# Tail of the last batch: the SiLU, the output projection, the residual add and the final stores, with their PSUM banks and semaphores

A Trainium2 kernel in raw Bass, reviewed for correctness before it was run.

## The reference

~~~python
import numpy as np
import jax
import jax.numpy as jnp
def _softmax(x, axis=-1):
    return jax.nn.softmax(x, axis=axis)
def _gelu(x):
    return jax.nn.gelu(x, approximate=True)
def _silu(x):
    return jax.nn.silu(x)
def _sigmoid(x):
    return jax.nn.sigmoid(x)
def _layernorm(x, axis=-1, eps=1e-05):
    m = jnp.mean(x, axis=axis, keepdims=True)
    v = jnp.var(x, axis=axis, keepdims=True)
    return (x - m) / jnp.sqrt(v + eps)
def _scatter_add(tgt, idx, src, axis=0):
    return tgt.at[idx].add(src)
def _segment_sum(src, seg, n):
    return jax.ops.segment_sum(src, seg, n)
kernel_name = 'mk_cond_seq_d1_seqx_r4_3995c1'
def setup_inputs(seed: int=0):
    np.random.seed(seed)
    _w = jnp.asarray
    def _rec_inputs():
        import jax
        import jax.numpy as jnp
        _rk = jax.random.key(seed)
        x = 7.22e-05 + 1 * jax.random.normal(jax.random.fold_in(_rk, 1), (8, 512, 256), jnp.float32)
        _lenS = 512 - jax.random.randint(jax.random.fold_in(_rk, 7), (8,), 0, max(1, 512 // 4) + 1, jnp.int32)
        _lenS2 = 512 - jax.random.randint(jax.random.fold_in(_rk, 8), (8,), 0, max(1, 512 // 4) + 1, jnp.int32)
        cond_2048 = 0.00386106 + 1.00199 * jax.random.normal(jax.random.fold_in(_rk, 11), (8, 512), jnp.float32)
        _validS = jnp.arange(512)[None, :] < _lenS[:, None]
        _validS2 = jnp.arange(512)[None, :] < _lenS2[:, None]
        _causal = jnp.tril(jnp.ones((512, 512), dtype=bool))
        mask_BxS_ff1 = jnp.where(jnp.ones((8, 512), dtype=bool), 1.0, 0.0).astype(jnp.float32)
        return (x, cond_2048, mask_BxS_ff1)
    x, cond_2048, mask_BxS_ff1 = _rec_inputs()
    def _L0_cond_setup():
        import jax, jax.numpy as jnp
        import numpy as np
        B, T, D, H, TE = (8, 256, 256, 16, 512)
        LN_EPS = 1e-05
        def layer_norm(x, w, b):
            m = jnp.mean(x, axis=-1, keepdims=True)
            v = jnp.var(x, axis=-1, keepdims=True)
            return (x - m) / jnp.sqrt(v + LN_EPS) * w + b
        key = jax.random.key(seed)
        ks = jax.random.split(key, 8)
        s = lambda k, sh: jax.random.normal(k, sh, jnp.float32) * 0.02
        return dict(x=jax.random.normal(ks[0], (B, T, D), jnp.float32), emb=jax.random.normal(ks[1], (B, TE), jnp.float32), src_mask=jnp.ones((B, T), jnp.float32), norm_w=jnp.ones((D,), jnp.float32), norm_b=jnp.zeros((D,), jnp.float32), q_w=s(ks[2], (D, D)), q_b=jnp.zeros((D,), jnp.float32), k_w=s(ks[3], (D, D)), k_b=jnp.zeros((D,), jnp.float32), v_w=s(ks[4], (D, D)), v_b=jnp.zeros((D,), jnp.float32), emb_w=s(ks[5], (TE, 2 * D)), emb_b=jnp.zeros((2 * D,), jnp.float32), sb_norm_w=jnp.ones((D,), jnp.float32), sb_norm_b=jnp.zeros((D,), jnp.float32), out_w=s(ks[6], (D, D)), out_b=jnp.zeros((D,), jnp.float32))
    _L0_cond_all = _L0_cond_setup()
    _L0_cond_in = {k: v for k, v in _L0_cond_all.items() if k in ('norm_w', 'norm_b', 'q_w', 'q_b', 'k_w', 'k_b', 'v_w', 'v_b', 'emb_w', 'emb_b', 'sb_norm_w', 'sb_norm_b', 'out_w', 'out_b')}
    del _L0_cond_all
    return {'x': x, 'cond_2048': cond_2048, 'mask_BxS_ff1': mask_BxS_ff1, 'L0_cond_norm_w': _L0_cond_in['norm_w'], 'L0_cond_norm_b': _L0_cond_in['norm_b'], 'L0_cond_q_w': _L0_cond_in['q_w'], 'L0_cond_q_b': _L0_cond_in['q_b'], 'L0_cond_k_w': _L0_cond_in['k_w'], 'L0_cond_k_b': _L0_cond_in['k_b'], 'L0_cond_v_w': _L0_cond_in['v_w'], 'L0_cond_v_b': _L0_cond_in['v_b'], 'L0_cond_emb_w': _L0_cond_in['emb_w'], 'L0_cond_emb_b': _L0_cond_in['emb_b'], 'L0_cond_sb_norm_w': _L0_cond_in['sb_norm_w'], 'L0_cond_sb_norm_b': _L0_cond_in['sb_norm_b'], 'L0_cond_out_w': _L0_cond_in['out_w'], 'L0_cond_out_b': _L0_cond_in['out_b']}
def reference(x, cond_2048, mask_BxS_ff1, L0_cond_norm_w, L0_cond_norm_b, L0_cond_q_w, L0_cond_q_b, L0_cond_k_w, L0_cond_k_b, L0_cond_v_w, L0_cond_v_b, L0_cond_emb_w, L0_cond_emb_b, L0_cond_sb_norm_w, L0_cond_sb_norm_b, L0_cond_out_w, L0_cond_out_b):
    import jax
    import jax.numpy as jnp
    def _L0_cond_ref(x, emb, src_mask, norm_w, norm_b, q_w, q_b, k_w, k_b, v_w, v_b, emb_w, emb_b, sb_norm_w, sb_norm_b, out_w, out_b):
        import jax, jax.numpy as jnp
        import numpy as np
        B, T, D, H, TE = (8, 256, 256, 16, 512)
        LN_EPS = 1e-05
        def layer_norm(x, w, b):
            m = jnp.mean(x, axis=-1, keepdims=True)
            v = jnp.var(x, axis=-1, keepdims=True)
            return (x - m) / jnp.sqrt(v + LN_EPS) * w + b
        Bx, Tx, Dx = x.shape
        xn = layer_norm(x, norm_w, norm_b)
        q = (xn @ q_w + q_b).reshape(Bx, Tx, H, -1)
        k = (xn @ k_w + k_b).reshape(Bx, Tx, H, -1)
        att = jnp.einsum('bnhl,bmhl->bnmh', q, k)
        mask = src_mask.reshape(Bx, 1, Tx, 1)
        att = att + (1.0 - mask) * -1000000.0
        att = jax.nn.softmax(att, axis=2)
        v = ((xn @ v_w + v_b) * src_mask[:, :, None]).reshape(Bx, Tx, H, -1)
        y = jnp.einsum('bnmh,bmhl->bnhl', att, v).reshape(Bx, Tx, Dx)
        e = jax.nn.silu(emb) @ emb_w + emb_b
        scale, shift = jnp.split(e[:, None, :], 2, axis=2)
        h = layer_norm(y, sb_norm_w, sb_norm_b) * (1.0 + scale) + shift
        h = jax.nn.silu(h) @ out_w + out_b
        return x + h
    x = _L0_cond_ref(x, cond_2048, mask_BxS_ff1, L0_cond_norm_w, L0_cond_norm_b, L0_cond_q_w, L0_cond_q_b, L0_cond_k_w, L0_cond_k_b, L0_cond_v_w, L0_cond_v_b, L0_cond_emb_w, L0_cond_emb_b, L0_cond_sb_norm_w, L0_cond_sb_norm_b, L0_cond_out_w, L0_cond_out_b)
    return x
_drawn_inputs = setup_inputs
def setup_inputs(seed=0):
    import zlib
    import numpy as np
    out = dict(_drawn_inputs(seed))
    spreads = {'L0_cond_norm_w': (1.0, 0.6),
     'L0_cond_norm_b': (0.0, 0.272),
     'L0_cond_q_b': (0.0, 0.8),
     'L0_cond_k_b': (0.0, 2.0),
     'L0_cond_v_b': (0.0, 0.1),
     'L0_cond_emb_b': (0.0, 0.1),
     'L0_cond_sb_norm_w': (1.0, 0.2),
     'L0_cond_sb_norm_b': (0.0, 0.364),
     'L0_cond_out_b': (0.0, 0.1)}
    factors = {'L0_cond_q_w': 2.667}
    for name, (base, spread) in spreads.items():
        noise = np.random.default_rng([zlib.crc32(name.encode()), seed]).standard_normal(out[name].shape)
        drawn = base * np.exp(spread * noise) if base else spread * noise
        out[name] = jnp.asarray(drawn.astype(out[name].dtype))
    for name, factor in factors.items():
        out[name] = (out[name] * factor).astype(out[name].dtype)
    return out
~~~

## The kernel before

This version passed the check below.

Parts that the change does not touch are left out, as marked.

~~~python
from contextlib import ExitStack
import concourse.bass as bass
from concourse import mybir
F32 = mybir.dt.float32
BF16 = mybir.dt.bfloat16
ALU = mybir.AluOpType
ACT = mybir.ActivationFunctionType
AXIS_X = mybir.AxisListType.X
P = 128
B, T, D = 8, 512, 256
HEADS = 16
HD = D // HEADS
TE = 512
EPS = 1e-5
MASKED = 1000000.0
CH = T // P
KD = D // P
KE = TE // P
GH = 4
NG = HEADS // GH
GC = GH * HD
STEPS = NG * CH
UNITS = STEPS * GH
MAX_LEAD = 6
PAIRS = GH // 2
P_SLOTS = 4
ST_BANKS = 2
PARTS = 3
COPIES = PARTS + 1
HALF = P // 2
ROWS_PROD = 3 * HD
ROWS_MX = PARTS + ROWS_PROD
ROW_MAX = ROWS_MX
ROWS_ALL = HALF + ROWS_MX
VW = 32
X_DMAS = 2
QK_DMAS = 2 * KD + 2
V_DMAS = 2
EMB_DMAS = 9
OWN_DMAS = 6
REST_DMAS = 4
TWO_ONES = 1.0 + 0x3F80 / 2 ** 23
A, Z, AZ = (0,), (1,), (0, 1)
JOBS = {
# ... lines 45 to 50 left out
FIRST_JOBS = {1: ("xturn", 0, 1, AZ), 2: ("xturn", 1, 1, AZ), 3: ("proj", 0, 1, AZ), 5: ("vproj", 0, 1, AZ),
              6: ("proj", 1, 1, AZ), 7: ("vproj", 1, 1, AZ), 8: ("proj", 2, 1, AZ)}
SIDE = {1: ("yturn", 3, -1), 5: ("yturn", 0, 0), 7: ("hturn", 0, -1), 9: ("yturn", 1, 0),
        11: ("hturn", 1, -1), 13: ("yturn", 2, 0)}
LAST_JOBS = {0: ("proj", 3, 0, AZ), 9: ("outp", 0, -1, A), 10: ("outp", 0, -1, Z), 11: ("outp", 1, -1, A),
             12: ("outp", 1, -1, Z)}
LAST_SIDE = {1: ("yturn", 3, -1), 5: ("yturn", 0, 0), 6: ("hturn", 0, -1), 7: ("hturn", 1, -1),
             9: ("yturn", 1, 0), 13: ("yturn", 2, 0)}
LAST_LATE = {(1, 2): ("proj", 3, 0), (7, 2): ("hturn", 0, -1), (8, 2): ("hturn", 1, -1)}
WIDE_STEP = 11
TURNS = {2: 1, 6: 2, 10: 3, 14: 4}
TURN_OF = {3: 2, 0: 6, 1: 10, 2: 14}
LATE = {(1, 2): ("proj", 3, 0), (6, 1): ("proj", 0, 1), (8, 2): ("hturn", 0, -1), (10, 1): ("proj", 1, 1),
        (12, 2): ("hturn", 1, -1), (14, 1): ("proj", 2, 1)}
LATE_FIRST = {(11, 0): ("proj", 1, 1), (14, 1): ("proj", 2, 1)}
X_STAT = {(10, 2): (0,), (11, 0): (1,), (11, 2): (2,), (12, 0): (3,), (13, 0): (4,)}
Y_STAT = {(2, 2): (0,), (3, 0): (1,), (3, 2): (2,), (4, 0): (3, 4)}
X_STAT_FIRST = 5
TURN_STEP = 8
EMBEDDING = {13: (0,), 14: (1, 2), 15: (3,)}
EMBEDDING_LOADS = (0, 1, 2, 3, 5, 6, 7, 9, 10)
WARM_FIRST = {2: 5, 8: 4}
WARM_MASK = 12
WARM_MAX = {(0, 0): 3, (0, 1): 3, (1, 0): 3, (1, 1): 3, (2, 0): 3, (2, 1): 3, (3, 0): 3, (3, 1): 6,
            (4, 0): 3, (4, 1): 3, (5, 0): 3, (6, 0): 3}
WARM_LAST = 18
WARM_TAIL = 5
# ... lines 78 to 96 left out
def turn_at(b, step):
# ... lines 98 to 100 left out
    return i % NG, b + i // NG
def exists(batch):
    return not isinstance(batch, int) or 0 <= batch < B
def job_exists(kind, b, db):
# ... lines 105 to 114 left out
def attention_layer(nc, x, cond, mask, norm_w, norm_b, q_w, q_b, k_w, k_b, v_w, v_b,
                    emb_w, emb_b, sb_w, sb_b, out_w, out_b, out):
    with ExitStack() as ctx:
        def sb(name, shape, dt=F32):
            return ctx.enter_context(nc.sbuf_tensor(name, shape, dt))
        def psum(name, shape, dt=F32):
            return ctx.enter_context(nc.psum_tensor(name, shape, dt))
        def sem(name):
            return ctx.enter_context(nc.semaphore(name))
# ... lines 124 to 171 left out
        v_rows = sb("v_rows", [P, CH, HEADS, VW])
        probs = sb("probs", [P, P_SLOTS, GH, T])
        y_t = sb("y_t", [P, T])
        y_recip = sb("y_recip", [P, CH, GH])
        y = sb("y", [P, CH, D])
        y_stats = sb("y_stats", [P, CH, 6])
        y_mv = sb("y_mv", [P, CH, 2])
        y_last_stats = sb("y_last_stats", [P, CH, 2, 6])
        y_negmean = sb("y_negmean", [P, CH])
        y_vareps = sb("y_vareps", [P, CH])
        y_rstd = sb("y_rstd", [P, CH])
        y_norm = sb("y_norm", [P, CH, D])
        h_tanh = sb("h_tanh", [P, KD, T])
        h_lin = sb("h_lin", [P, KD, T])
        h_t = sb("h_t", [P, KD, T])
        x_res = sb("x_res", [P, CH, D])
        out_sb = sb("out_sb", [P, CH, D])
        st_ps = [psum(f"st_ps{i}", [P, T]) for i in range(ST_BANKS)]
        mx_ps = [psum(f"mx_ps{i}", [P, 2, T]) for i in range(PAIRS)]
        pv_ps = psum("pv_ps", [P, T])
        job_ps = psum("job_ps", [P, T])
        qk_dram = nc.dram_tensor("qk_dram", (NG, COPIES, HD, 2 * GH, T), BF16, kind="Internal").ap()
        mask_dram = nc.dram_tensor("mask_dram", (B, PARTS, T), BF16, kind="Internal").ap()
        x_loaded = sem("x_loaded")
        res_loaded = sem("res_loaded")
        cond_loaded = sem("cond_loaded")
        mask_loaded = sem("mask_loaded")
        norm_loaded = sem("norm_loaded")
        qk_loaded = sem("qk_loaded")
        v_loaded = sem("v_loaded")
        mask_saved = sem("mask_saved")
# ... lines 203 to 212 left out
        tanh_ready = sem("tanh_ready")
        mask_turned = sem("mask_turned")
        mask_col_ready = sem("mask_col_ready")
        silu_ready = sem("silu_ready")
        cond_turned = sem("cond_turned")
        cond_ready = sem("cond_ready")
        emb_ready = sem("emb_ready")
        emb_loaded = sem("emb_loaded")
        maskp_ready = sem("maskp_ready")
        setup_chain = sem("setup_chain")
        pool_chain = sem("pool_chain")
        split_chain = sem("split_chain")
        setup_done = sem("setup_done")
        last_norm = [sem(f"last_norm{i}") for i in range(2)]
        last_turned = sem("last_turned")
        last_tanh = sem("last_tanh")
        last_lin = sem("last_lin")
        last_h = sem("last_h")
        max_ready = sem("max_ready")
        st_ready = sem("st_ready")
        pv_done = sem("pv_done")
        turned = {k: sem(f"{k}_done") for k in ("proj", "yturn", "cturn", "xturn", "hturn", "outp", "vproj")}
        max_done = sem("max_done")
        exp_done = sem("exp_done")
        full_ready = sem("full_ready")
        part0_ready = sem("part0_ready")
        rest_ready = sem("rest_ready")
        part1_ready = sem("part1_ready")
        part2_ready = sem("part2_ready")
        max_split = sem("max_split")
        xt_ready = sem("xt_ready")
        v_plain_ready = sem("v_plain_ready")
        v_biased_ready = sem("v_biased_ready")
        v_ready = sem("v_ready")
# ... lines 247 to 265 left out
        out_dram = out.rearrange("b (c p) f -> b p c f", p=P)
        def batch_of(view, batch):
            return view[bass.ds(batch, 1)].rearrange("a p c f -> (a p) c f")
        def emptied(kind, i, batch):
# ... lines 270 to 285 left out
            for back in range(t - 1, t - STEPS, -1):
                if isinstance(b, int) and b == 0 and back < 0:
                    return None
                job = job_at(b, back)
                if job and 1 in job[3]:
                    return emptied(*job[0:3])
            return None
        def run(engine, body, stop=B - 1):
            for b in (-1, 0, 1):
                body(b)
            with engine.Fori(2, stop) as b:
                body(b)
            for b in range(stop, B + 1):
                body(b)
        last_ps = [[mx_ps[i][:, k, :] for k in range(KD)] for i in range(2)]
        last_out = [job_ps, st_ps[1]]
        wide_ps = [st_ps[0][:, :], st_ps[1][:, :], mx_ps[1][:, 0, :], mx_ps[1][:, 1, :]]
        def st_bank(b, t, h):
            return wide_ps[h] if wide(b, t) else st_ps[h % ST_BANKS][:, :]
        def in_prologue(batch, i):
            return isinstance(batch, int) and batch == 0 and i < NG - 1
        def last_body(b):
            return isinstance(b, int) and b == B
        def copies(i, side, own, rest):
            heads = slice(side * GH + PAIRS * own, side * GH + PAIRS * (own + 1))
            of = qk_dram[i, rest:rest + PARTS, :, heads, :].rearrange("s l h t -> l s (h t)")
            return of if side == 0 else of[:, ::-1]
        def fill_rows(engine, i, half, own):
            at = HALF * half + PARTS
            heads = slice(PAIRS * own, PAIRS * (own + 1))
            filled = own_filled[i] if half == own else rest_filled[i]
# ... lines 317 to 330 left out
        def _(pe):
# ... lines 332 to 338 left out
            for c in range(CH):
                mm = pe.transpose(st_ps[0][:, c * B:(c + 1) * B], mask_in[:, c * P:(c + 1) * P], ident[0:B, 0:B])
            mm.then_inc(mask_turned, 1)
            keep_warm(pv_ps, WARM_MASK)
            def turn_cond():
                pe.wait_ge(silu_ready, 1)
                for k in range(KE):
                    mm = pe.transpose(st_ps[1][:, k * B:(k + 1) * B], cond_silu[:, k * P:(k + 1) * P], ident[0:B, 0:B])
                mm.then_inc(cond_turned, 1)
            def embedding(m):
                if m == 0:
# ... lines 350 to 352 left out
                for k in range(KE):
                    mm = pe.matmul(job_ps[:, m * B:(m + 1) * B], w_e[:, k, m * P:(m + 1) * P], cond_t[:, k, :],
                                   start=(k == 0), stop=(k == KE - 1))
                mm.then_inc(emb_ready, 1)
            def max_quad(b, t):
                ahead = t + MAX_LEAD
# ... lines 359 to 386 left out
            def max_turn(b, t):
# ... lines 388 to 390 left out
                pe.wait_ge(max_done, PAIRS * CH * (NG * d + i + 1))
                pe.transpose(mx_ps[1][0:GH * CH, 0, 0:P], negmax[:, i % 2, :], ident[:, :]).then_inc(turned["cturn"], 1)
            def st_unit(b, t, h):
                if not exists(b):
# ... lines 395 to 412 left out
            def pv_step(b, t):
# ... lines 414 to 421 left out
                for h in range(GH):
                    mm = pe.matmul(pv_ps[VW * h:VW * (h + 1), :], v_rows[:, c, g * GH + h, :], probs[:, t % P_SLOTS, h, :],
                                   start=(c == 0), stop=(c == CH - 1), tile_position=(0, VW * h), skip_group_check=True)
                mm.then_inc(pv_done, 1)
            def last_rows():
                keep_warm(st_ps[0], WARM_LAST)
                for half in range(2):
                    pe.wait_ge(last_norm[half], 2)
                    for k in range(KD):
                        for c in range(2):
                            mm = pe.transpose(last_ps[half][k][:, c * P:(c + 1) * P],
                                              y_norm[:, 2 * half + c, k * P:(k + 1) * P], ident[:, :])
                        mm.then_inc(last_turned, 1)
                keep_warm(st_ps[0], WARM_TAIL)
                for half in range(2):
                    pe.wait_ge(last_h, half + 1)
                    for c in range(2):
                        tok = (2 * half + c) * P
                        for k in range(KD):
                            mm = pe.matmul(last_out[half][:, c * D:(c + 1) * D], h_t[:, k, tok:tok + P], w_o[:, k, :],
                                           start=(k == 0), stop=(k == KD - 1))
                    mm.then_inc(turned["outp"], 1)
            def job(t, b):
                if not job_at(b, t):
                    return
                kind, i, d, halves = job_at(b, t)
                ps, freed = job_bank(kind, i, b), bank_freed(t, b)
                if freed:
                    wait(pe, *freed)
                if isinstance(b, int) and b == 1 and t == 0:
                    pe.wait_ge(setup_chain, 6 + 2 * KD)
                if kind == "proj":
                    if isinstance(d, int) and d == 0 and i == 0:
                        pe.wait_ge(qk_loaded, QK_DMAS * 16)
                    pe.wait_ge(xt_ready, KD * (d + 1))
                    for k in halves:
                        mm = pe.matmul(ps, w_qk[:, k, i, :], x_norm_t[:, k, :], start=(k == 0), stop=(k == KD - 1))
# ... lines 459 to 471 left out
                else:
                    pe.wait_ge(h_ready, KD * (d + 1))
                    for c in halves:
                        tok = (2 * i + c) * P
# ... lines 476 to 478 left out
                if 1 in halves:
                    mm.then_inc(turned[kind], 1)
            def side(t, b):
                if not side_at(b, t):
# ... lines 483 to 499 left out
                else:
                    pe.wait_ge(y_norm_ready, CH * (d + 1))
                    for c in range(CH):
                        mm = pe.transpose(ps[:, c * P:(c + 1) * P], y_norm[:, c, i * P:(i + 1) * P], ident[:, :])
                mm.then_inc(turned[kind], 1)
            def body(b):
                for t in range(STEPS):
# ... lines 507 to 530 left out
        def _(act):
# ... lines 532 to 542 left out
            def read_job(b, t, half):
# ... lines 544 to 547 left out
                if kind == "proj" and half == 1:
# ... lines 549 to 553 left out
                    act.activation(qk_parts[:, 0, :], ps, ACT.Identity,
                                   bias=qkb_col[:, i:i + 1]).then_inc(part0_ready, 1)
                elif half == 1:
                    return
                elif kind == "proj":
                    act.wait_ge(turned["proj"], NG * d + i + 1)
                    wait(act, rest_ready, NG * d + i)
                    act.activation(qk_full[:, :], ps, ACT.Identity, bias=qkb_col[:, i:i + 1]).then_inc(full_ready, 1)
                elif kind == "xturn":
                    act.wait_ge(turned["xturn"], KD * d + i + 1)
                    wait(act, turned["proj"], NG * d)
                    act.activation(x_norm_t[:, i, :], ps, ACT.Identity, bias=nb_col[:, i:i + 1],
                                   scale=nw_col[:, i:i + 1]).then_inc(xt_ready, 1)
                elif kind == "vproj":
                    act.wait_ge(turned["vproj"], 2 * d + i + 1)
                    wait(act, v_biased_ready, NG * d)
                    act.copy(v_plain[:, 2 * i:2 * i + 2, :], ps.rearrange("p (c f) -> p c f", f=D)
                             ).then_inc(v_plain_ready, 1)
            def read_side(b, t, half):
# ... lines 573 to 575 left out
                if half == 0:
                    act.wait_ge(turned["hturn"], KD * d + i + 1)
                    act.wait_ge(mod_ready, d + 1)
                    wait(act, h_ready, KD * d)
                    act.activation(h_lin[:, i, :], mx_ps[0][:, 0, :], ACT.Identity, bias=mod_now[:, 1, i:i + 1],
                                   scale=mod_now[:, 0, i:i + 1]).then_inc(h_lin_ready, 1)
                else:
                    act.wait_ge(h_lin_ready, KD * d + i + 1)
                    act.activation(h_tanh[:, i, :], h_lin[:, i, :], ACT.Tanh).then_inc(h_tanh_ready, 1)
            def fill_half(i):
                if i == 0:
# ... lines 587 to 603 left out
            def yt_copy(b, t):
# ... lines 605 to 608 left out
                act.wait_ge(pv_done, STEPS * b + CH * (g + 1))
                wait(act, turned["yturn"], NG * b + g)
                act.copy(y_t[:, :], pv_ps[:, :]).then_inc(yt_ready, 1)
            def body(b):
                for t in range(STEPS):
                    exp_unit(b, t, 0)
                    exp_unit(b, t, 1)
                    read_job(b, t - 1, 1)
                    read_side(b, t - 1, 1)
                    if t % CH == 0:
                        yt_copy(b, t)
                    if isinstance(b, int) and b == 0 and t in EMBEDDING_LOADS:
                        load_embedding(EMBEDDING_LOADS.index(t))
                    exp_unit(b, t, 2)
                    exp_unit(b, t, 3)
                    read_job(b, t, 0)
                    read_side(b, t, 0)
                if isinstance(b, int) and b == -1:
                    place_first_max()
                if last_body(b):
                    last_rows()
            def last_rows():
                act.wait_ge(mod_ready, B)
                act.wait_ge(h_ready, KD * (B - 1))
                for half in range(2):
                    at = half * 2 * P
                    for k in range(KD):
                        act.wait_ge(last_turned, KD * half + k + 1)
                        if k == 1:
                            act.wait_ge(last_lin, KD * half + 1)
                        act.activation(h_tanh[:, k, at:at + 2 * P], last_ps[half][k][:, 0:2 * P], ACT.Tanh,
                                       bias=mod_now[:, 1, k:k + 1], scale=mod_now[:, 0, k:k + 1]).then_inc(last_tanh, 1)
            run(act, body)
        @block.vector
        def _(dve):
            dve.memset(warm_in[:, :].bitcast(F32), 0.0).then_inc(warm_ready, 1)
            dve.memset(k_rows[0:HALF + P // 4, 0:NG // 2, :, :].bitcast(F32), TWO_ONES).then_inc(k_preset, 1)
            def mask_rows():
                dve.wait_ge(mask_loaded, 16)
                dve.tensor_scalar(mask_bias[:, :], mask_in[:, :], -1.0, MASKED, ALU.add, ALU.mult).then_inc(setup_chain, 1)
                dve.wait_ge(setup_chain, 1)
                dve.tensor_copy(mask_parts[:, 0, :], mask_bias[:, :]).then_inc(setup_chain, 1)
                dve.wait_ge(setup_chain, 2)
                dve.tensor_tensor(mask_rest[:, 0, :], mask_bias[:, :], mask_parts[:, 0, :], ALU.subtract).then_inc(setup_chain, 1)
                dve.wait_ge(setup_chain, 3)
                dve.tensor_copy(mask_parts[:, 1, :], mask_rest[:, 0, :]).then_inc(setup_chain, 1)
                dve.wait_ge(setup_chain, 4)
# ... lines 656 to 661 left out
            def silu_of_cond():
# ... lines 663 to 665 left out
                dve.wait_ge(setup_chain, 6)
                dve.tensor_scalar(cond_silu[:, :], cond_tanh[:, :], 0.5, None, ALU.mult).then_inc(silu_ready, 1)
            def first_parts():
                dve.wait_ge(part0_ready, 1)
# ... lines 670 to 674 left out
            def read_embedding():
                dve.wait_ge(emb_ready, 2 * KD)
                for m in range(2 * KD):
                    dve.tensor_scalar(emb_t[:, m, :], job_ps[:, m * B:(m + 1) * B], eb_col[:, m:m + 1],
                                      1.0 if m < KD else 0.0, ALU.add, ALU.add).then_inc(setup_chain, 1)
            def mix_embedding():
                dve.wait_ge(setup_chain, 6 + 2 * KD)
                for k in range(KD):
                    dve.tensor_scalar(mod_full[:, 0, k, :], emb_t[:, k, :], sbw_col[:, k:k + 1], None, ALU.mult)
                    dve.scalar_tensor_tensor(mod_full[:, 1, k, :], emb_t[:, k, :], sbb_col[:, k:k + 1], emb_t[:, KD + k, :],
                                             ALU.mult, ALU.add).then_inc(setup_chain, 1)
                dve.wait_ge(setup_chain, 6 + 3 * KD)
                dve.tensor_scalar(mod_half[:, :, :, :], mod_full[:, :, :, :], 0.5, None, ALU.mult).then_inc(setup_done, 1)
            def max_pair(b, t, j):
                ahead = t + MAX_LEAD
# ... lines 690 to 693 left out
                if c == 0 and j == 0:
                    wait(dve, turned["cturn"], NG * mb + g - 1)
                dve.wait_ge(max_ready, 2 * (PAIRS * (STEPS * mb + step) + j + 1))
                by_pair = negmax[:, g % 2, :].rearrange("p (a j c) -> p a j c", a=2, c=CH)
# ... lines 698 to 700 left out
            def moments(raw, mv, negmean, vareps, bn, ready, d):
# ... lines 702 to 706 left out
                dve.tensor_scalar(negmean[:, :], mv[:, :, 0], -1.0, None, ALU.mult)
                dve.tensor_scalar(vareps[:, :], mv[:, :, 1], EPS, None, ALU.add).then_inc(ready, 1)
            def half_norm(src, dst, negmean, rstd, rstd_ready, norm_ready, d):
                dve.wait_ge(rstd_ready, d + 1)
                for c in range(1, CH):
                    dve.tensor_scalar(dst[:, c, :], src[:, c, :], negmean[:, c:c + 1], rstd[:, c:c + 1],
                                      ALU.add, ALU.mult).then_inc(norm_ready, 1)
            def split_max(b, t):
                if not turn_at(b, t):
                    return
                i, d = turn_at(b, t)
                ps, n = mx_ps[1][0:GH * CH, 0, 0:P], NG * d + i
                dve.wait_ge(turned["cturn"], n + 1)
                if not isinstance(d, int) or n >= 2:
                    lap, slot = (d, i - 2) if i >= 2 else (d - 1, i - 2 + NG)
# ... lines 722 to 726 left out
            def read_job(b, t):
                if side_at(b, t) and side_at(b, t)[0] == "yturn":
                    _, i, d = side_at(b, t)
                    by_head = mx_ps[0][:, 0, :].rearrange("p (c h w) -> p c h w", h=GH, w=VW)
                    dve.wait_ge(turned["yturn"], NG * d + i + 1)
                    wait(dve, y_ready, NG * d + i)
                    dve.reciprocal(y_recip[:, :, :], by_head[:, :, :, HD]).then_inc(recip_ready, 1)
                    dve.wait_ge(recip_ready, NG * d + i + 1)
                    wait(dve, y_norm_ready, CH * d)
                    dve.tensor_tensor(y[:, :, i * GC:(i + 1) * GC].rearrange("p c (h l) -> p c h l", l=HD),
                                      by_head[:, :, :, 0:HD],
                                      y_recip[:, :, :].unsqueeze(3).broadcast_to((P, CH, GH, HD)),
                                      ALU.mult).then_inc(y_ready, 1)
                if job_at(b, t) and job_at(b, t)[0] == "outp" and 1 in job_at(b, t)[3]:
                    _, i, d, _ = job_at(b, t)
                    dve.wait_ge(turned["outp"], 2 * d + i + 1)
                    dve.wait_ge(res_ready, d + 1)
                    wait(dve, out_saved, 2 * 16 * d)
                    dve.tensor_tensor(out_sb[:, 2 * i:2 * i + 2, :], job_ps[:, :].rearrange("p (c f) -> p c f", f=D),
                                      x_res[:, 2 * i:2 * i + 2, :], ALU.add).then_inc(out_ready, 1)
            def late_job(b, t, place):
                if not late_at(b, t, place):
# ... lines 749 to 755 left out
                elif kind == "hturn":
                    dve.wait_ge(h_tanh_ready, KD * d + i + 1)
                    wait(dve, turned["outp"], 2 * d)
                    dve.scalar_tensor_tensor(h_t[:, i, :], h_tanh[:, i, :], 1.0, h_lin[:, i, :], ALU.add, ALU.mult
                                             ).then_inc(h_ready, 1)
            def x_stat(d, at):
                if at == 0:
                    dve.wait_ge(x_loaded, X_DMAS * 16 * (d + 1))
# ... lines 764 to 766 left out
                else:
                    moments(x_stats, x_mv, x_negmean, x_vareps, x_bn, x_stat_ready, d)
            def y_stat(d, at):
                if at == 0:
                    dve.wait_ge(y_ready, NG * (d + 1))
# ... lines 772 to 787 left out
            def last_stats(part):
                dve.wait_ge(y_ready, NG * (B - 1) + NG - 1 + part)
                first, stop = ((0, D - GC), (D - GC, D))[part]
                for c in range(CH):
                    dve.bn_stats(y_last_stats[:, c, part, :], y[:, c, first:stop]).then_inc(y_bn, 1)
            def last_rows():
                done = 2 * CH * (B - 1)
                dve.wait_ge(y_bn, done + 2 * CH)
                dve.memset(spacer[:, :], 0.0)
                for c in range(CH):
                    dve.bn_aggr(y_mv[:, c, :], y_last_stats[:, c, :, :].rearrange("p a s -> p (a s)")).then_inc(y_bn, 1)
                dve.wait_ge(y_bn, done + 3 * CH)
                dve.tensor_scalar(y_negmean[:, :], y_mv[:, :, 0], -1.0, None, ALU.mult)
                dve.tensor_scalar(y_vareps[:, :], y_mv[:, :, 1], EPS, None, ALU.add).then_inc(y_stat_ready, 1)
                dve.wait_ge(y_rstd_ready, B)
                dve.wait_ge(turned["hturn"], KD * (B - 1))
                for half in range(2):
                    c = 2 * half + 1
                    dve.tensor_scalar(y_norm[:, c, :], y[:, c, :], y_negmean[:, c:c + 1], y_rstd[:, c:c + 1],
                                      ALU.add, ALU.mult).then_inc(last_norm[half], 1)
                dve.wait_ge(mod_ready, B)
                dve.wait_ge(turned["outp"], 2 * (B - 1))
                for half in range(2):
                    at = half * 2 * P
                    dve.wait_ge(last_turned, KD * half + KD)
                    for k in (1, 0):
                        if k == 0:
                            dve.wait_ge(last_tanh, KD * half + 1)
                        dve.tensor_scalar(h_lin[:, k, at:at + 2 * P], last_ps[half][k][:, 0:2 * P], mod_now[:, 0, k:k + 1],
                                          mod_now[:, 1, k:k + 1], ALU.mult, ALU.add).then_inc(last_lin, 1)
                    dve.wait_ge(last_tanh, KD * half + KD)
                    dve.wait_ge(last_lin, KD * half + KD)
                    dve.scalar_tensor_tensor(h_t[:, :, at:at + 2 * P], h_tanh[:, :, at:at + 2 * P], 1.0,
                                             h_lin[:, :, at:at + 2 * P], ALU.add, ALU.mult).then_inc(last_h, 1)
                dve.wait_ge(res_ready, B)
                dve.wait_ge(out_saved, 2 * 16 * (B - 1))
                for half in range(2):
                    dve.wait_ge(turned["outp"], 2 * (B - 1) + half + 1)
                    dve.tensor_tensor(out_sb[:, 2 * half:2 * half + 2, :], last_out[half][:, :].rearrange("p (c f) -> p c f", f=D),
                                      x_res[:, 2 * half:2 * half + 2, :], ALU.add).then_inc(out_ready, 1)
            def body(b):
                if isinstance(b, int) and b == -1:
                    for at in range(CH + 1):
                        x_stat(0, at)
                    half_norm(x_in, x_norm, x_negmean, x_rstd, x_rstd_ready, x_norm_ready, 0)
                    mask_rows()
                    dve.memset(k_rows[0:HALF + P // 4, NG // 2:NG, :, :].bitcast(F32), TWO_ONES).then_inc(k_preset, 1)
                    first_parts()
                    silu_of_cond()
                for t in range(STEPS):
                    if t == 0 and isinstance(b, int) and b == 1:
                        read_embedding()
                    read_job(b, t - 1)
                    late_job(b, t, 0)
                    stats_at(b, t, 0)
# ... lines 843 to 851 left out
                    if t == TURN_STEP - 1 and isinstance(b, int) and b == -1:
                        dve.wait_ge(cond_turned, 1)
                        dve.tensor_copy(cond_t[:, :, :], st_ps[1][:, 0:KE * B].rearrange("p (k b) -> p k b", b=B)).then_inc(cond_ready, 1)
                    if last_body(b) and 0 < t < 3:
                        last_stats(t - 1)
# ... lines 857 to 860 left out
        def _(pool):
# ... lines 862 to 867 left out
            pool.wait_ge(consts_ready, 1)
            def preset_q(first):
                groups, done = slice(first, first + 2), 3 * first // 2
                pool.memset(q_rows[0:HALF + P // 4, groups, :, :].bitcast(F32), 0.0).then_inc(q_preset, 1)
# ... lines 872 to 885 left out
            def root(vareps, rstd, stat_ready, rstd_ready, d):
                pool.wait_ge(stat_ready, d + 1)
                pool.tensor_tensor(rstd[:, :], vareps[:, :], exponent[:, :], ALU.pow).then_inc(rstd_ready, 1)
            def scale(src, dst, negmean, rstd, rstd_ready, norm_ready, d, chunks):
                wait_apart(pool, consts_ready, rstd_ready, d + 1)
                for c in range(chunks):
                    pool.tensor_scalar(dst[:, c, :], src[:, c, :], negmean[:, c:c + 1], rstd[:, c:c + 1],
                                       ALU.add, ALU.mult).then_inc(norm_ready, 1)
            def last_norms():
                pool.wait_ge(y_stat_ready, B)
                pool.tensor_tensor(y_rstd[:, :], y_vareps[:, :], exponent[:, :], ALU.pow).then_inc(y_rstd_ready, 1)
                pool.wait_ge(y_rstd_ready, B)
                for half in range(2):
                    c = 2 * half
                    pool.tensor_scalar(y_norm[:, c, :], y[:, c, :], y_negmean[:, c:c + 1], y_rstd[:, c:c + 1],
                                       ALU.add, ALU.mult).then_inc(last_norm[half], 1)
            def take_rest(b, i, db):
                if not exists(b + db):
# ... lines 904 to 940 left out
            def body(b):
# ... lines 942 to 967 left out
                if exists(b - 1):
                    pool.wait_ge(res_loaded, 16 * b)
                    pool.tensor_tensor(x_res[:, :, :], x_res[:, :, :],
                                       ob_row[:, :].unsqueeze(1).broadcast_to((P, CH, D)), ALU.add).then_inc(res_ready, 1)
                if last_body(b):
                    last_norms()
# ... lines 974 to 988 left out
        def _(sp):
            def load_x(d):
                for c in range(X_DMAS):
                    sp.dma_start(x_in[:, 2 * c:2 * c + 2, :], batch_of(x_dram, d)[:, 2 * c:2 * c + 2, :]).then_inc(x_loaded, 16)
            load_x(0)
            with nc.allow_non_contiguous_dma(reason="small vectors, once"):
                for dst, src in ((nb_col, norm_b), (nw_col, norm_w)):
                    sp.dma_start(dst[:, :], src.rearrange("(k p) -> p k", p=P)).then_inc(norm_loaded, 16)
                sp.dma_start(cond_in[:, :], cond[:, :]).then_inc(cond_loaded, 16)
                sp.dma_start(mask_in[:, :], mask[:, :]).then_inc(mask_loaded, 16)
                loads = [(w_qk[:, k, :, n * GC:(n + 1) * GC], w[k * P:(k + 1) * P, :].rearrange("p (g c) -> p g c", c=GC))
                         for k in range(KD) for n, w in enumerate((q_w, k_w))]
# ... lines 1001 to 1003 left out
                for dst, src in loads:
                    sp.dma_start(dst, src).then_inc(qk_loaded, 16)
                sp.dma_start(w_v[:, :, :], v_w.rearrange("(k p) n -> p k n", p=P)).then_inc(v_loaded, 16)
                sp.dma_start(vb_row[:, :], v_b.rearrange("(a n) -> a n", a=1).broadcast_to((P, D))).then_inc(v_loaded, 16)
            sp.wait_ge(x_norm_ready, CH)
            load_x(1)
            sp.wait_ge(maskp_ready, 1)
            sp.dma_start(mask_dram[:, :, :], mask_parts[:, :, :]).then_inc(mask_saved, 16)
            def spread(b, i, db):
                d, n = b + db, NG * (b + db) + i
                def save(copy, part, ready):
                    sp.wait_ge(ready, n + 1)
                    sp.dma_start(qk_dram[i, copy].rearrange("l h t -> h l t"), qk_parts[:, part, :]
                                 ).then_inc(rest_saved if copy == PARTS else copies_saved, 16)
# ... lines 1018 to 1022 left out
                if exists(d):
                    save(2, 1, part1_ready)
                    save(3, 2, part2_ready)
                    if first and i == 0:
                        sp.wait_ge(mask_saved, 16)
                        sp.wait_ge(q_preset, 3)
                        sp.wait_ge(k_preset, 1)
                    if first and i == 2:
                        sp.wait_ge(k_preset, 2)
                        sp.wait_ge(q_preset, 6)
                    for half in range(2):
                        sp.dma_start(k_rows[HALF * half:HALF * half + PARTS, i, PAIRS * half:PAIRS * (half + 1), :],
# ... lines 1035 to 1038 left out
            def place_max(b, i):
                if not turn_at(b, TURN_OF[i]):
                    return
                g, d = turn_at(b, TURN_OF[i])
                sp.wait_ge(max_split, NG * d + g + 1)
                for part in range(1 if isinstance(d, int) and d == 0 and g == 0 else 2):
                    sp.dma_start(max_row(g, part), max_parts[:, g % 2, part:part + 1, :]).then_inc(max_filled[g], 16)
            def body(b):
                if exists(b - 1):
                    wait_apart(sp, maskp_ready, out_ready, 2 * (b - 1))
                    sp.dma_start(x_res[:, :, :], batch_of(x_dram, b - 1)).then_inc(res_loaded, 16)
                spread(b, 3, 0)
                spread(b, 0, 1)
                if exists(b + 2) and not (isinstance(b, int) and b == -1):
                    wait_apart(sp, maskp_ready, x_norm_ready, CH * (b + 2))
                    load_x(b + 2)
                spread(b, 1, 1)
                spread(b, 2, 1)
                for i in range(2):
                    if exists(b - 1):
                        wait_apart(sp, maskp_ready, out_ready, 2 * (b - 1) + i + 1)
                        sp.dma_start(batch_of(out_dram, b - 1)[:, 2 * i:2 * i + 2, :], out_sb[:, 2 * i:2 * i + 2, :]
                                     ).then_inc(out_saved, 16)
            run(sp, body, B - 2)
            sp.wait_ge(out_saved, 2 * 16 * B)
_INS = ["x", "cond_2048", "mask_BxS_ff1", "L0_cond_norm_w", "L0_cond_norm_b", "L0_cond_q_w", "L0_cond_q_b",
        "L0_cond_k_w", "L0_cond_k_b", "L0_cond_v_w", "L0_cond_v_b", "L0_cond_emb_w", "L0_cond_emb_b",
        "L0_cond_sb_norm_w", "L0_cond_sb_norm_b", "L0_cond_out_w", "L0_cond_out_b"]
def kernel(**inputs):
    import numpy as _np
    import concourse.bacc as _bacc
    from concourse import mybir as _mybir
    from concourse.bass_utils import run_bass_kernel_spmd as _run
    nc = _bacc.Bacc("TRN2", target_bir_lowering=False, num_devices=1)
    arrays, args = {}, []
    for name in _INS:
        a = _np.ascontiguousarray(inputs[name])
        arrays[f"in_{name}"] = a
        args.append(nc.dram_tensor(f"in_{name}", a.shape, _mybir.dt.from_np(a.dtype), kind="ExternalInput").ap())
    args.append(nc.dram_tensor("out_0", (B, T, D), F32, kind="ExternalOutput").ap())
# ... lines 1079 to 1082 left out
~~~

## The change

After the last batch's attention nothing overlaps the final norm, SiLU, projection and store, so the change shortens that chain. ScalarE computes the modulated SiLU straight from the transposed rows in one `ACT.Silu` pass per half and feature block, with scale and bias from `mod_full`. This replaces the tanh on ScalarE and the affine and product on VectorE, and a one-column dummy activation brings the table in early. The projection starts on each feature block as soon as it is ready and gives each 128-token chunk its own PSUM bank. The residual add therefore goes chunk by chunk and the stores go in three pieces (chunks 0–1, chunk 2, chunk 3), with the last store issued from the ScalarE queue.

~~~diff
--- before.py
+++ after.py
@@ -183,8 +183,9 @@
         y_norm = sb("y_norm", [P, CH, D])
         h_tanh = sb("h_tanh", [P, KD, T])
         h_lin = sb("h_lin", [P, KD, T])
         h_t = sb("h_t", [P, KD, T])
+        last_warm = sb("last_warm", [P, 1])
         x_res = sb("x_res", [P, CH, D])
         out_sb = sb("out_sb", [P, CH, D])
         st_ps = [psum(f"st_ps{i}", [P, T]) for i in range(ST_BANKS)]
         mx_ps = [psum(f"mx_ps{i}", [P, 2, T]) for i in range(PAIRS)]
@@ -224,11 +225,11 @@
         split_chain = sem("split_chain")
         setup_done = sem("setup_done")
         last_norm = [sem(f"last_norm{i}") for i in range(2)]
         last_turned = sem("last_turned")
-        last_tanh = sem("last_tanh")
-        last_lin = sem("last_lin")
         last_h = sem("last_h")
+        last_chunk = sem("last_chunk")
+        last_out = sem("last_out")
         max_ready = sem("max_ready")
         st_ready = sem("st_ready")
         pv_done = sem("pv_done")
         turned = {k: sem(f"{k}_done") for k in ("proj", "yturn", "cturn", "xturn", "hturn", "outp", "vproj")}
@@ -297,9 +298,9 @@
                 body(b)
             for b in range(stop, B + 1):
                 body(b)
         last_ps = [[mx_ps[i][:, k, :] for k in range(KD)] for i in range(2)]
-        last_out = [job_ps, st_ps[1]]
+        last_out_ps = [job_ps, st_ps[1], st_ps[0], pv_ps]
         wide_ps = [st_ps[0][:, :], st_ps[1][:, :], mx_ps[1][:, 0, :], mx_ps[1][:, 1, :]]
         def st_bank(b, t, h):
             return wide_ps[h] if wide(b, t) else st_ps[h % ST_BANKS][:, :]
         def in_prologue(batch, i):
@@ -433,15 +434,16 @@
                                               y_norm[:, 2 * half + c, k * P:(k + 1) * P], ident[:, :])
                         mm.then_inc(last_turned, 1)
                 keep_warm(st_ps[0], WARM_TAIL)
                 for half in range(2):
-                    pe.wait_ge(last_h, half + 1)
-                    for c in range(2):
-                        tok = (2 * half + c) * P
-                        for k in range(KD):
-                            mm = pe.matmul(last_out[half][:, c * D:(c + 1) * D], h_t[:, k, tok:tok + P], w_o[:, k, :],
+                    for k in range(KD):
+                        pe.wait_ge(last_h, KD * half + k + 1)
+                        for c in range(2):
+                            tok = (2 * half + c) * P
+                            mm = pe.matmul(last_out_ps[2 * half + c][:, 0:D], h_t[:, k, tok:tok + P], w_o[:, k, :],
                                            start=(k == 0), stop=(k == KD - 1))
-                    mm.then_inc(turned["outp"], 1)
+                            if k == KD - 1:
+                                mm.then_inc(last_chunk, 1)
             def job(t, b):
                 if not job_at(b, t):
                     return
                 kind, i, d, halves = job_at(b, t)
@@ -627,18 +629,18 @@
                     place_first_max()
                 if last_body(b):
                     last_rows()
             def last_rows():
-                act.wait_ge(mod_ready, B)
-                act.wait_ge(h_ready, KD * (B - 1))
+                act.activation(last_warm[:, :], eb_col[:, 0:1], ACT.Silu)
+                act.wait_ge(turned["outp"], 2 * (B - 1))
                 for half in range(2):
                     at = half * 2 * P
                     for k in range(KD):
                         act.wait_ge(last_turned, KD * half + k + 1)
-                        if k == 1:
-                            act.wait_ge(last_lin, KD * half + 1)
-                        act.activation(h_tanh[:, k, at:at + 2 * P], last_ps[half][k][:, 0:2 * P], ACT.Tanh,
-                                       bias=mod_now[:, 1, k:k + 1], scale=mod_now[:, 0, k:k + 1]).then_inc(last_tanh, 1)
+                        act.activation(h_t[:, k, at:at + 2 * P], last_ps[half][k][:, 0:2 * P], ACT.Silu,
+                                       bias=mod_full[:, 1, k, B - 1:B], scale=mod_full[:, 0, k, B - 1:B]).then_inc(last_h, 1)
+                act.wait_ge(last_out, CH)
+                act.dma_start(batch_of(out_dram, B - 1)[:, CH - 1:CH, :], out_sb[:, CH - 1:CH, :]).then_inc(out_saved, 16)
             run(act, body)
         @block.vector
         def _(dve):
             dve.memset(warm_in[:, :].bitcast(F32), 0.0).then_inc(warm_ready, 1)
@@ -804,28 +806,14 @@
                 for half in range(2):
                     c = 2 * half + 1
                     dve.tensor_scalar(y_norm[:, c, :], y[:, c, :], y_negmean[:, c:c + 1], y_rstd[:, c:c + 1],
                                       ALU.add, ALU.mult).then_inc(last_norm[half], 1)
-                dve.wait_ge(mod_ready, B)
-                dve.wait_ge(turned["outp"], 2 * (B - 1))
-                for half in range(2):
-                    at = half * 2 * P
-                    dve.wait_ge(last_turned, KD * half + KD)
-                    for k in (1, 0):
-                        if k == 0:
-                            dve.wait_ge(last_tanh, KD * half + 1)
-                        dve.tensor_scalar(h_lin[:, k, at:at + 2 * P], last_ps[half][k][:, 0:2 * P], mod_now[:, 0, k:k + 1],
-                                          mod_now[:, 1, k:k + 1], ALU.mult, ALU.add).then_inc(last_lin, 1)
-                    dve.wait_ge(last_tanh, KD * half + KD)
-                    dve.wait_ge(last_lin, KD * half + KD)
-                    dve.scalar_tensor_tensor(h_t[:, :, at:at + 2 * P], h_tanh[:, :, at:at + 2 * P], 1.0,
-                                             h_lin[:, :, at:at + 2 * P], ALU.add, ALU.mult).then_inc(last_h, 1)
                 dve.wait_ge(res_ready, B)
                 dve.wait_ge(out_saved, 2 * 16 * (B - 1))
-                for half in range(2):
-                    dve.wait_ge(turned["outp"], 2 * (B - 1) + half + 1)
-                    dve.tensor_tensor(out_sb[:, 2 * half:2 * half + 2, :], last_out[half][:, :].rearrange("p (c f) -> p c f", f=D),
-                                      x_res[:, 2 * half:2 * half + 2, :], ALU.add).then_inc(out_ready, 1)
+                for c in range(CH):
+                    dve.wait_ge(last_chunk, c + 1)
+                    dve.tensor_tensor(out_sb[:, c, :], last_out_ps[c][:, 0:D], x_res[:, c, :],
+                                      ALU.add).then_inc(last_out, 1)
             def body(b):
                 if isinstance(b, int) and b == -1:
                     for at in range(CH + 1):
                         x_stat(0, at)
@@ -1054,14 +1042,17 @@
                     load_x(b + 2)
                 spread(b, 1, 1)
                 spread(b, 2, 1)
                 for i in range(2):
-                    if exists(b - 1):
+                    if exists(b - 1) and not last_body(b):
                         wait_apart(sp, maskp_ready, out_ready, 2 * (b - 1) + i + 1)
                         sp.dma_start(batch_of(out_dram, b - 1)[:, 2 * i:2 * i + 2, :], out_sb[:, 2 * i:2 * i + 2, :]
                                      ).then_inc(out_saved, 16)
             run(sp, body, B - 2)
-            sp.wait_ge(out_saved, 2 * 16 * B)
+            for first, stop in ((0, 2), (2, 3)):
+                sp.wait_ge(last_out, stop)
+                sp.dma_start(batch_of(out_dram, B - 1)[:, first:stop, :], out_sb[:, first:stop, :]).then_inc(out_saved, 16)
+            sp.wait_ge(out_saved, 2 * 16 * B + 16)
 _INS = ["x", "cond_2048", "mask_BxS_ff1", "L0_cond_norm_w", "L0_cond_norm_b", "L0_cond_q_w", "L0_cond_q_b",
         "L0_cond_k_w", "L0_cond_k_b", "L0_cond_v_w", "L0_cond_v_b", "L0_cond_emb_w", "L0_cond_emb_b",
         "L0_cond_sb_norm_w", "L0_cond_sb_norm_b", "L0_cond_out_w", "L0_cond_out_b"]
 def kernel(**inputs):
~~~

## The check

The check is the build for the chip, then a run in the instruction-level simulator with its race detector on. The run must end, and the outputs must be finite and agree with the reference within bounds. The ways it can end:

A. it passes
B. a data race: two accesses to the same memory (SBUF, PSUM or DRAM) that nothing orders, a PSUM bank conflict among them
C. a semaphore race: a wait that different increments can meet, or an increment or clear that is not ordered with a wait and can change what the wait sees
D. deadlock or hang: instructions wait on each other for ever, whether the build finds the cycle, the simulator stops, or the run times out
E. NaN or inf turns up in an output or on the way
F. wrong values: finite, but they differ from the reference by more than the check allows
G. a read of memory that was never written or still holds another tile's data, or an access out of bounds
H. the build refuses the kernel: no space, an operand or instruction that the hardware rules do not allow, or a check of the builder such as low-precision accumulation
I. the chip stops the program with an error

## The review, before the run

**PSUM banks, the riskiest part.** `last_out_ps = [job_ps, st_ps[1], st_ps[0], pv_ps]` names four separate one-bank tensors; two of them are new in this role.
- `pv_ps`: its last reader is ScalarE's `act.copy(y_t[:, :], pv_ps[:, :])` for group 3, at t=0 of body B. TensorE's own `yturn` 3 at step 1 reads that `y_t`, so it needs `yt_ready` before `last_rows` begins. The wait itself is in omitted lines, but the old kernel needed it too.
- `st_ps[0]`: `keep_warm(st_ps[0], WARM_TAIL)` writes it earlier on the same engine. The real matmul opens with `start=(k == 0)`, which clears the bank's bits, so it overwrites. The exp readers finished before the last `pv_step` could consume `probs`.
- `job_ps`: VectorE's last read is the add for batch B-2. `last_h` now comes from ScalarE, so the old VectorE edge is gone. TensorE still passes `pe.wait_ge(last_norm[half], 2)`, which needs one increment from each of VectorE and Pool. VectorE's increment follows that read in its in-order queue.
- `st_ps[1]`: used for this before, and ordered as before.

Two accumulation groups are open at once in each half, but in different banks, so neither `start` clears the other's bits (the Trainium skill, "PSUM — Partial Sum Buffer"). VectorE reads bank c only after `last_chunk >= c + 1`, while TensorE writes other banks. ScalarE reads `mx_ps[half][:, k]` after `last_turned >= KD * half + k + 1`, and each k is a whole bank.

**`h_t`.** The writer is now ScalarE. The batch B-2 projection read `h_t` on TensorE, and `act.wait_ge(turned["outp"], 2 * (B - 1))` = 14 covers it. The last projection no longer increments `turned["outp"]`, so 14 is also its final value. TensorE waits 1, 2, 3, 4 on `last_h`, and ScalarE increments in that same (half, k) order. VectorE's earlier `h_t` writes are ordered through `h_ready` and then `turned["outp"]`.

**`mod_full`.** The `mod_ready` wait was dropped from this tail. The values are written once, before `setup_done`. ScalarE already waited on `mod_ready` in `read_side` for earlier batches, downstream of that setup. `mod_full[:, 1, k, B - 1:B]` is [P, 1], with batch as the last dimension.

**`eb_col`.** It is loaded with the embedding and consumed by VectorE before the modulation values exist, so the same chain orders the dummy read. `last_warm` has no reader.

**Counts.**
- `last_chunk`: 4 increments, waits 1 to 4.
- `last_out`: 4 increments; SP waits 2 and 3, ScalarE waits 4.
- `out_ready` stops at 14. SP's x_res reload needs 2*(B-1) = 14, and its waits for 15 and 16 are skipped by `not last_body(b)`.
- `out_saved`: 14 stores × 16 = 224, plus three × 16, is 272 = `2 * 16 * B + 16`. The final wait needs every increment. VectorE's wait for 224 comes before any last-batch store can be issued.

**Deadlock.** The order is norms, transposes, SiLU, matmul, add, store. No engine waits on a later stage of its own chain.

**Output coverage.** SP stores chunks 0–1 and chunk 2, and ScalarE stores chunk 3. The SBUF slices and DRAM rows are disjoint. VectorE's `out_saved` wait protects `out_sb` from batch B-2's stores.

**Numerics.** The old path used half the affine z and formed lin·(1+tanh(lin)), which equals SiLU(z). `mod_full` is the unhalved pair, (1+scale)·w and (1+scale)·b + shift, so `Silu(scale·y + bias)` agrees with the reference.

**Build.** The semaphore count is unchanged, SBUF grows by one column, and the operand shapes match. `last_out` is now a semaphore; every visible use of the old list was renamed.

**Least trusted place.** `ACT.Silu` is not visible anywhere in the earlier kernel. It needs its own table load and support in the simulator. The Trainium skill, "ScalarE: Activation LUTs", lists it as a normal function. The next doubt is the `pv_ps` reuse, which rests on an omitted wait.

Chances: A 86%, B 4%, C 2%, D 1%, E 1%, F 2%, G 1%, H 2%, I 1%.

Forecast: A.

## The result

The version passed the check.

## An earlier try

An earlier version of this change failed with a data race:

~~~text
PsumBankConflict: PSUM bank conflict (core 0): DVE READ(job_ps) and the earlier PE WRITE(job_ps) both use PSUM bank 7, partitions 0-31, and nothing orders them: the earlier instruction is PE instruction #2127 and engine DVE is only synchronized with PE instructions through #2126. Two engines may not access one 2048-byte PSUM bank within the same 32-partition quadrant at the same time, reads included and whether or not their bytes overlap (here partitions 0-127 on PE and 0-127 on DVE): the bank is one single-ported RAM per partition and the hardware does not arbitrate. On trn2 the NEFF runs to completion and NRT reports TRAINIUM_NC_ERROR_TYPE_PSUM_COLLISION (NRT_EXEC_COMPLETED_WITH_ERR, code 1004), a colliding read can return corrupted data and a colliding Activation or DVE write is mostly dropped; measured for every pairing of a PE write, an Activation read or write and a DVE read or write in one block, clean across quadrants and across banks. Order the two with a semaphore wait, or put them on different banks. (neuron-cc's scheduler fences such pairs, in a pass concourse does not run; Tile serializes the accesses to each PSUM bank.)
[cut]
~~~

From that version to this one:

~~~diff
--- before.py
+++ after.py
@@ -293,19 +293,19 @@
             return None
         def run(engine, body, stop=B - 1):
             for b in (-1, 0, 1):
                 body(b)
             with engine.Fori(2, stop) as b:
                 body(b)
             for b in range(stop, B + 1):
                 body(b)
         last_ps = [[mx_ps[i][:, k, :] for k in range(KD)] for i in range(2)]
-        last_out_ps = [job_ps, st_ps[1]]
+        last_out_ps = [job_ps, st_ps[1], st_ps[0], pv_ps]
         wide_ps = [st_ps[0][:, :], st_ps[1][:, :], mx_ps[1][:, 0, :], mx_ps[1][:, 1, :]]
         def st_bank(b, t, h):
             return wide_ps[h] if wide(b, t) else st_ps[h % ST_BANKS][:, :]
         def in_prologue(batch, i):
             return isinstance(batch, int) and batch == 0 and i < NG - 1
         def last_body(b):
             return isinstance(b, int) and b == B
         def copies(i, side, own, rest):
             heads = slice(side * GH + PAIRS * own, side * GH + PAIRS * (own + 1))
@@ -433,20 +433,20 @@
                             mm = pe.transpose(last_ps[half][k][:, c * P:(c + 1) * P],
                                               y_norm[:, 2 * half + c, k * P:(k + 1) * P], ident[:, :])
                         mm.then_inc(last_turned, 1)
                 keep_warm(st_ps[0], WARM_TAIL)
                 for half in range(2):
                     for k in range(KD):
                         pe.wait_ge(last_h, KD * half + k + 1)
                         for c in range(2):
                             tok = (2 * half + c) * P
-                            mm = pe.matmul(last_out_ps[half][:, c * D:(c + 1) * D], h_t[:, k, tok:tok + P], w_o[:, k, :],
-                                           start=(k == 0), stop=(k == KD - 1), skip_group_check=True)
+                            mm = pe.matmul(last_out_ps[2 * half + c][:, 0:D], h_t[:, k, tok:tok + P], w_o[:, k, :],
+                                           start=(k == 0), stop=(k == KD - 1))
                             if k == KD - 1:
                                 mm.then_inc(last_chunk, 1)
             def job(t, b):
                 if not job_at(b, t):
                     return
                 kind, i, d, halves = job_at(b, t)
                 ps, freed = job_bank(kind, i, b), bank_freed(t, b)
                 if freed:
                     wait(pe, *freed)
@@ -805,19 +805,19 @@
                 dve.wait_ge(turned["hturn"], KD * (B - 1))
                 for half in range(2):
                     c = 2 * half + 1
                     dve.tensor_scalar(y_norm[:, c, :], y[:, c, :], y_negmean[:, c:c + 1], y_rstd[:, c:c + 1],
                                       ALU.add, ALU.mult).then_inc(last_norm[half], 1)
                 dve.wait_ge(res_ready, B)
                 dve.wait_ge(out_saved, 2 * 16 * (B - 1))
                 for c in range(CH):
                     dve.wait_ge(last_chunk, c + 1)
-                    dve.tensor_tensor(out_sb[:, c, :], last_out_ps[c // 2][:, c % 2 * D:(c % 2 + 1) * D], x_res[:, c, :],
+                    dve.tensor_tensor(out_sb[:, c, :], last_out_ps[c][:, 0:D], x_res[:, c, :],
                                       ALU.add).then_inc(last_out, 1)
             def body(b):
                 if isinstance(b, int) and b == -1:
                     for at in range(CH + 1):
                         x_stat(0, at)
                     half_norm(x_in, x_norm, x_negmean, x_rstd, x_rstd_ready, x_norm_ready, 0)
                     mask_rows()
                     dve.memset(k_rows[0:HALF + P // 4, NG // 2:NG, :, :].bitcast(F32), TWO_ONES).then_inc(k_preset, 1)
                     first_parts()
~~~

## Which parts matter

Each of these was run through the same check:

- the change without its part at lines 1058 to 1063 (from `if exists(b - 1):`) of the kernel before: deadlocked ("DeadlockException: Deadlock detected! / simulate(): machine quiescent with 5 timeline(s) still parked — deadlock: /   core 0 I-5518: parked on SemWait { wait: SyncWait { sync_type: semaphore, id: 185, ant_name: Some("out_ready"), wait_mode: sem_ge_imm, wait_value: Some(15), wait_reg: None }, receive_overhead_ns: 0 }")

## Why

**Four banks for four chunks.** The earlier try kept `last_out_ps = [job_ps, st_ps[1]]`, so chunks 0 and 1 shared `job_ps`. Its PE order in half 0 was: k=0 for c=0 and c=1, then k=1 for c=0, which raised `last_chunk` to 1, then k=1 for c=1. VectorE's `dve.wait_ge(last_chunk, c + 1)` therefore let it read `job_ps` for chunk 0 with PE's next matmul into that bank still unordered. The tool reported this pair: DVE READ against PE WRITE, "and nothing orders them". Disjoint columns did not help, because the rule is per bank and quadrant.

In this version the matmul writes `last_out_ps[2 * half + c][:, 0:D]` and VectorE reads `last_out_ps[c][:, 0:D]`. After `last_chunk` reaches c+1, PE writes no more to bank c; its remaining matmuls go to other banks. Two banks alternated by chunk parity would bring the conflict back: half 1 could write `job_ps` while chunk 0 is still being read (not run).

**Accumulation.** The loop now runs k outside and c inside, so two groups are open at once. In the earlier try both groups of a half began with `start=(k == 0)` in one bank, under `skip_group_check=True`. By the Trainium skill's page "PSUM — Partial Sum Buffer", the second start would clear the first group's bits, and chunk 0's k=1 matmul would overwrite its k=0 sum instead of adding. The race stopped that run first, so the wrong sum was not run. One bank per group removes this too.

**Reuse of `pv_ps` and `st_ps[0]`.** PE's first projection matmul waits on `last_h`, which ScalarE raises. In ScalarE's queue `yt_copy` at t=0 of the last body, and the exps of the earlier bodies, stand before `last_rows`. The last read of `pv_ps` is thus ordered before its new write. `keep_warm` writes `st_ps[0]` on PE itself.

**`h_t`.** ScalarE now overwrites it, and PE read it for batch B-2. `act.wait_ge(turned["outp"], 2 * (B - 1))` asks for 14, the full count of the seven earlier batches at two each. The transposes that raise `last_turned` appear to come after those reads in PE's queue, so ScalarE's wait on `last_turned` looks like a second edge (not run).

**`out_ready` and SP.** `out_ready` now stops at 14, because the last adds raise `last_out`. On SP the per-half store loop in the last body stands before the new stores that follow `run(sp, body, B - 2)`. Without `and not last_body(b)` SP waits there for 2·7+0+1 = 15. VectorE, in its own `last_rows`, no longer raises `out_ready`, so no instruction holds that increment. The run without lines 1058 to 1063, which lacked the new SP stores and the new final wait as well as the guard, deadlocked on `out_ready` with `wait_value: Some(15)`; SP reaches that wait before it would reach the other two.

**`out_saved`.** Fourteen earlier stores give 224 and three last ones give 48, so 272 = `2 * 16 * B + 16`. The last three wait on `last_out`, which VectorE raises only after its own wait for 224. They cannot meet that wait early.

**Values.** The old path used halved modulation with 1+tanh. `ACT.Silu` takes the unhalved `mod_full`, with 1.0 already added to the scale part in `read_embedding`. Passing `mod_now`, which appears to hold the halved pair, would give SiLU of half the argument (not run). Dropping the `mod_ready` wait here raised no race in the run: ScalarE waited on it in `read_side` for earlier batches, and that semaphore appears to follow the setup, in lines left out.

**Not settled.** No run removed the `turned["outp"]` wait or changed the modulation operands. The deadlock text names one of five parked timelines; the other four are not shown.

## On a chip

The run shows that the simulator accepts `ACT.Silu` and agrees with the reference within its bounds; the skill's "ScalarE: Activation LUTs" page lists Silu without an error budget for it. Whether the dummy `last_warm` activation really hides the table load, and what the change gains in time, rests on nothing shown.

## The review in hindsight

The forecast was right. The deciding step was "VectorE reads bank c only after `last_chunk >= c + 1`, while TensorE writes other banks", together with the remark that two open groups sit in different banks. The earlier try broke the first of these and failed. The count "`out_ready` stops at 14", with the waits for 15 and 16 skipped, is what the run without lines 1058 to 1063, the guard among them, confirmed.

One real flaw is that the review left `pv_ps` as a doubt "which rests on an omitted wait". A visible order closes it: PE's projection waits on `last_h`, raised by ScalarE, whose in-order queue already holds `act.copy(y_t[:, :], pv_ps[:, :])`. The review used this kind of argument for `job_ps` through `last_norm`, and could have used it here. The same edge also orders the projection's write of `st_ps[0]` after the exps that read it. The review's chain through `probs` was sound there, and it is the one that covers `keep_warm`, which writes `st_ps[0]` before any wait on `last_h`.

## What to carry to other kernels

When a consumer's wait is split from per half to per chunk, check which PSUM bank the producer writes next, not which columns: a matmul into the same bank and quadrant that nothing orders with the read is a conflict even on disjoint bytes. When the contraction loop moves outside the chunk loop, count the accumulation groups open per bank, since each start clears the whole bank's bits in the quadrants it writes. When an increment moves to a new semaphore, list every wait on the old one and compare it with the new final count; a leftover wait for 15 against 14 hung the run that lacked the guard.
